# A change to a kernel

A Trainium2 kernel in raw Bass. Each change is traced through the code before it is run; then its result is given, and at the end why.

## The inputs

From the reference program:

~~~python
kernel_name = 'mk_flamingo_gated_d1_seqx_r4_9b02d5'
~~~

The reference program's inputs, by name, type and shape:

~~~text
x: float32 [1, 2048, 256]
ctx_1024: float32 [1, 1601, 256]
g_xattn: float32 [1]
g_ffn: float32 [1]
L0_xattn_ln_l_w: float32 [256]
L0_xattn_ln_l_b: float32 [256]
L0_xattn_ln_c_w: float32 [256]
L0_xattn_ln_c_b: float32 [256]
L0_xattn_Wq: float32 [256, 1024]
L0_xattn_Wkv: float32 [256, 2048]
L0_xattn_Wo: float32 [1024, 256]
L0_xattn_bo: float32 [256]
L0_ffn_w_gate: float32 [768, 256]
L0_ffn_w_up: float32 [768, 256]
L0_ffn_w_down: float32 [256, 768]
~~~

## The kernel

This version passes the check below. Parts that the changes do not touch are left out, as marked.

~~~python
from contextlib import ExitStack
import concourse.bass as bass
from concourse import mybir
ALU = mybir.AluOpType
ACT = mybir.ActivationFunctionType
AX_X = mybir.AxisListType.X
F32 = mybir.dt.float32
F32R = mybir.dt.float32r
I16 = mybir.dt.int16
I32 = mybir.dt.int32
U16T = mybir.dt.uint16
P = 128
N, S, DM = 2048, 1601, 256
H, DH = 16, 64
FF = 768
QB = 32
KT = DM // P
PAIRS = H // 2
NB = 512
NBS = N // NB
NT = N // P
# ... lines 22 to 28 left out
LN3 = ST + NT
# ... lines 30 to 32 left out
ORDER = [(t // NBS, t % NBS) for t in range(SEGS - 2 * NBS)]
# ... lines 34 to 44 left out
CLIP = 11.0
EXP_LO, EXP_HI = 1.6701700790245659e-05, 59874.14171519782
MAGIC = 12582912.0
QMAX = 32767.0
ROOT_MAGIC = 1597463007.0
NEWTON = 3
WMAX = 7.0
U16 = 65536.0
FT = FF // P
WBLK = FF // QB
FC = 2 * NB
# ... lines 56 to 61 stand in the diff
    return min(NB, KEYS - b * NB)
def steps_of(t):
    return FULL + (t + 1) % 2
def tiles_to(t, st=0):
    return (2 * FULL + 1) * (t // 2) + (FULL + 1) * (t % 2) + st
def sums_to(t, n=0):
    return FULL * t + n
def sums_after(t, st):
    if t % 2 == 0:
        return sums_to(t, max(st, 1)) if st < FULL else sums_to(t + 1, 2)
    return sums_to(t, 1 if st < 2 else st + 1)
# ... lines 73 to 90 left out
def kv_blocks(t):
    if t < SEGS - 2 * NBS:
        return [(t // NBS + 1, t % NBS)] if t else [(1, 0)]
    return {WT0 - 3: [(PAIRS - 1, 0)], WT0 - 2: [(PAIRS - 1, 1)], WT0 - 1: [(PAIRS - 1, 2), (PAIRS - 1, 3)]}.get(t, [])
def turn_of(t):
    return next((i for i, segs in enumerate(DENS) if t in segs), None)
def turn_in(t):
    return next((i for i, segs in enumerate(DENS) if segs[-1] == t - 1), None)
# ... lines 99 to 140 left out
def attention_ffn(nc, x, ctx_rows, g_xattn, g_ffn, ln_l_w, ln_l_b, ln_c_w, ln_c_b,
# ... lines 142 to 145 left out
    with ExitStack() as ctx:
        def sb(name, shape, dt=F32, stack=ctx):
            return stack.enter_context(nc.sbuf_tensor(name, shape, dt))
        def sem(name):
            return ctx.enter_context(nc.semaphore(name))
        xacc = sb("xacc", [P, NT, DM])
# ... lines 152 to 160 left out
        mv = sb("mv", [P, LN3 + NT, 2])
        lnt = sb("lnt", [P, 4, LN3 + NT])
        fst = sb("fst", [P, 6, 32])
        peak = sb("peak", [P, 2])
        peak_i = sb("peak_i", [P, 1], I16)
# ... lines 166 to 168 left out
        wdT = sb("wdT", [P, 2, FT, DM], F32R)
# ... lines 170 to 172 left out
        wgu = sb("wgu", [P, 2, 2, KT, FF], F32R)
        with ExitStack() as att:
            latT = sb("latT", [P, KT, N], stack=att)
# ... lines 176 to 194 left out
            wo_raw = sb("wo_raw", [P, 2, DM], stack=att)
            wo_g = sb("wo_g", [P, 2, DM], stack=att)
# ... lines 197 to 200 left out
            cblocks = [e_flat[:, 4 * 2 * NB:5 * 2 * NB], acc[:, 1, :, :].rearrange("p h n -> p (h n)"),
                       acc[:, 2, :, :].rearrange("p h n -> p (h n)"), e_flat[:, 5 * 2 * NB:5 * 2 * NB + DM]]
            cblocks = [a.rearrange("p (t d) -> p t d", d=DM) for a in cblocks]
        with ExitStack() as ffn:
            fsc = sb("fsc", [P, 5, 4], stack=ffn)
            fmax = sb("fmax", [P, 5, 2], stack=ffn)
            pre = sb("pre", [P, 5], stack=ffn)
            warm = sb("warm", [P, 1], stack=ffn)
            gt = sb("gt", [P, FT, N], stack=ffn)
            gi_more = sb("gi_more", [P, 2, 2, NB], I16, stack=ffn)
            with ExitStack() as first:
                hT = sb("hT", [P, 2, KT, N], F32R, stack=first)
# ... lines 213 to 224 stand in the diff
        ps = ctx.enter_context(psum)
        ps_s, ps_o, ps_m = ps[:, 0:4, :], ps[:, 4:6, :], ps[:, 6:8, :]
        sc = ps_s.rearrange("p (a h) n -> p a h n", h=2)
        in_ctx, in_x = [sem(f"in_ctx{b}") for b in range(SB)], [sem(f"in_x{b}") for b in range(NBS)]
        in_small, in_w = sem("in_small"), sem("in_w")
        w_loaded = [sem("w_loaded0"), sem("w_loaded1")]
        ident_zero, ident_done = sem("ident_zero"), sem("ident_done")
        dve_chain = sem("dve_chain")
        ctx_norm, lat_norm, lat_root, lat_pool = sem("ctx_norm"), sem("lat_norm"), sem("lat_root"), sem("lat_pool")
        w_inverse, w_scaled, w_round, w_quant = sem("w_inverse"), sem("w_scaled"), sem("w_round"), sem("w_quant")
        tanh_done, wo_scaled, bias_added, bias_scaled = sem("tanh_done"), sem("wo_scaled"), sem("bias_added"), sem("bias_scaled")
        in_wq, in_wkv = sem("in_wq"), sem("in_wkv")
        kvl_stored, klb_landed, vl_landed, wl_mult, wl_done = sem("kvl_stored"), sem("klb_landed"), sem("vl_landed"), sem("wl_mult"), sem("wl_done")
        el_exp, el_clip, el_stored, el_cols_landed = sem("el_exp"), sem("el_clip"), sem("el_stored"), sem("el_cols_landed")
        ebc_landed, el_spread_landed, den_whole, o_fixed, o_part = sem("ebc_landed"), sem("el_spread_landed"), sem("den_whole"), sem("o_fixed"), sem("o_part")
        job_ready = [sem("job_ready0"), sem("job_ready1")]
        job_taken = [sem("job_taken0"), sem("job_taken1")]
        w_high = sem("w_high")
        scores_ready, exp_done, clip_done, pv_done = sem("scores_ready"), sem("exp_done"), sem("clip_done"), sem("pv_done")
        summed = sem("summed")
        o_half, o_out = sem("o_half"), sem("o_out")
# ... lines 246 to 251 stand in the diff
        f1_ready, f1_out = sem("f1_ready"), sem("f1_out")
        gi_scalar, peak_gi, peak_sig, peak_su = sem("gi_scalar"), sem("peak_gi"), sem("peak_sig"), sem("peak_su")
        gi_done, sig_done, su_done = sem("gi_done"), sem("sig_done"), sem("su_done")
        gs_done, gq_done, ui_done, ui_pool, o_done = sem("gs_done"), sem("gq_done"), sem("ui_done"), sem("ui_pool"), sem("o_done")
        oi_done, o_high, o_low = sem("oi_done"), sem("o_high"), sem("o_low")
        f2_ready, f2_out, stored = sem("f2_ready"), sem("f2_out"), sem("stored")
        block = ctx.enter_context(nc.Block())
        def await_job(eng, key, seg=None):
            eng.wait_ge(job_ready[bank_of(key)], place_of(key, seg) + 1)
        def await_taken(eng, key, seg=None):
            eng.wait_ge(job_taken[bank_of(key)], place_of(key, seg) + 1)
        def await_all_taken(eng, keys, seg=None):
            for bank in range(2):
                mine = [key for key in keys if bank_of(key) == bank]
                if mine:
                    await_taken(eng, max(mine, key=JOBS.get), seg)
# ... lines 268 to 270 left out
        def chunk(a, e):
            f, b = 2 * (e // NBS), e % NBS
            return a[:, f:f + 2, b * NB:(b + 1) * NB]
        def h_piece(j):
            return hi16[:, j * NB:(j + 1) * NB]
        def f1_place(c):
            m, c = divmod(c, FT * NBS)
            return m, c // (2 * NBS) * 2 + c % 2, c // 2 % NBS
        def w_at(m, part, j):
            if m == 2:
                return wdT[:, part, :, :].rearrange("p f d -> p (f d)")[:, j * NB:(j + 1) * NB]
            return wgu[:, m, part, :, :].rearrange("p k f -> p (k f)")[:, j * NB:(j + 1) * NB]
        def gi_at(e):
            return (gi, gi_more)[e % GI_BUFS // 2][:, e % 2, :, :]
        def gi_by_scalar(e):
            return e % 3 == 2
        def await_ui(eng, e):
            if e < 2:
                eng.wait_ge(ui_pool, e + 1)
            else:
                eng.wait_ge(ui_done, e - 1)
        @block.sync
        def _(sp):
# ... lines 294 to 296 left out
            def load_x(b):
                sp.dma_start(xacc[:, 4 * b:4 * b + 4, :],
# ... lines 299 to 301 left out
            for n, a in enumerate((ln_l_w, ln_l_b, ln_c_w, ln_c_b)):
# ... lines 303 to 305 left out
            sp.dma_start(bo_t[:, :], bo.rearrange("(a n) -> a n", a=1).to_broadcast([P, DM])).then_inc(in_small, 16)
            def load_pair(p, parity):
                for n, (w, at) in enumerate(((Wq, 0), (Wkv, 0), (Wkv, H * DH))):
                    sp.dma_start(wst[:, parity, n, :, :],
                                 w[:, bass.ds(P * p + at, P)].rearrange("(k q) n -> q k n", q=P)).then_inc(w_loaded[parity], 16)
# ... lines 311 to 398 left out
            sp.wait_ge(stored, 16 * (GROUPS + 1))
        @block.gpsimd
        def _(pool):
# ... lines 402 to 407 left out
            pool.tensor_scalar(bo_t[:, :], bo_t[:, :], tg[:, 0:1], None, ALU.mult).then_inc(bias_scaled, 1)
            pool.wait_ge(bias_scaled, 1)
            pool.wait_ge(lat_root, 1)
            for t in range(4, NT):
                n = lat_at(t)
                pool.tensor_scalar(z[:, t, :], xacc[:, t, :], lnt[:, 1, n:n + 1], lnt[:, 3, n:n + 1],
                                   ALU.mult, ALU.add).then_inc(lat_pool, 1)
            pool.wait_ge(lat_norm, 4)
            pool.wait_ge(lat_pool, NT - 4)
            def run(seg):
                t0 = seg.t0
                p, b = ORDER[t0]
                if b == 0:
# ... lines 421 to 423 left out
                    pool.tensor_tensor(wo_g[:, p % 2, :], wo_raw[:, p % 2, :], tg[:, 0:1].to_broadcast([P, DM]),
                                       ALU.mult).then_inc(wo_scaled, 1)
            segments(pool, run)
            for e in range(FCH):
# ... lines 428 to 430 left out
                pool.tensor_scalar(su[:, e % 2, :, :], sg[:, e % 2, :, :], U16, 1.0, ALU.mult, ALU.mult).then_inc(su_done, 1)
                if e == 1:
                    pool.wait_ge(peak_sig, 1)
                    pool.tensor_scalar(peak_u[:, :], peak[:, 1:2], U16, 1.0, ALU.mult, ALU.mult).then_inc(peak_su, 1)
            pool.wait_ge(scale_done, 3)
            for e in range(2):
                pool.tensor_scalar(chunk(ui, e), chunk(up, e), fsc[:, 2, 2:3], 1.0, ALU.mult, ALU.mult).then_inc(ui_pool, 1)
        @block.scalar
        def _(act):
            act.wait_ge(in_small, 16 * 7)
            nc.scalar.activation(tg[:, :], gates[:, :], ACT.Tanh).then_inc(tanh_done, 1)
            def take_T(key, dst, n, w):
                k = key[2]
                await_job(act, key)
                nc.scalar.activation(dst[:, k, key[1] * NB:key[1] * NB + w], ps_m[:, bank_of(key), 0:w], ACT.Identity,
                                     bias=cols[:, n + 1, k:k + 1], scale=cols[:, n, k:k + 1]).then_inc(job_taken[bank_of(key)], 1)
# ... lines 447 to 487 left out
            def h_normalise(t):
                n = LN3 + t
                nc.scalar.activation(z[:, t, :], xacc[:, t, :], ACT.Identity,
                                     bias=lnt[:, 3, n:n + 1], scale=lnt[:, 1, n:n + 1]).then_inc(h_norm, 1)
# ... lines 492 to 506 left out
            def el_take():
# ... lines 508 to 510 left out
                nc.scalar.activation(el_one[:, :], ps_m[:, bank_of(key), :], ACT.Exp,
                                     scale=float(DH) ** -0.5).then_inc(job_taken[bank_of(key)], 1)
            def run(seg):
                t0 = seg.t0
                for st in range(steps_of(t0)):
# ... lines 516 to 520 left out
                    nc.scalar.activation(e_buf[:, g % E_BUFS, :, :], sc[:, g % 2, :, :], ACT.Exp,
                                         scale=float(DH) ** -0.5).then_inc(exp_done, 1)
# ... lines 523 to 544 left out
                    if st == 2:
# ... lines 546 to 554 left out
                        for m, j in WT_AT.get(t0, []):
# ... lines 556 to 568 left out
            for n in range(NT - NBS, NT - NBS + 2):
                h_normalise(n)
            nc.scalar.activation(warm[:, :], ones[:, 0:1], ACT.Sigmoid)
            act.wait_ge(scale_done, 1)
            for j in range(KT * NBS):
                k, b = j % KT, j // KT
                if k == 0:
                    act.wait_ge(hT_ready, max(j, 6) + 1)
                    nc.scalar.activation(h_piece(j), ps[:, j, :], ACT.Copy, scale=fsc[:, 0, 2:3]).then_inc(h_int_a, 1)
                act.wait_ge((h_int_a, h_int_v)[k], b + 1)
                nc.scalar.copy(hT[:, 0, k, b * NB:(b + 1) * NB], h_piece(j)).then_inc(h_high, 1)
            half = FT * NBS
# ... lines 581 to 586 stand in the diff
            for e in range(FCH):
                if e == 0:
                    act.wait_ge(scale_done, 2)
                    act.wait_ge(h_low, KT * NBS)
                if e >= 2:
                    act.wait_ge(su_done, e - 1)
                if gi_by_scalar(e):
                    act.wait_ge(gi_scalar, e // 3 + 1)
                else:
                    act.wait_ge(gi_done, e - e // 3 + 1)
                nc.scalar.activation(sg[:, e % 2, :, :], gi_at(e), ACT.Sigmoid, scale=fsc[:, 1, 1:2]).then_inc(sig_done, 1)
                if e == 1:
                    act.wait_ge(peak_gi, 1)
                    nc.scalar.activation(peak[:, 1:2], peak_i[:, :], ACT.Sigmoid, scale=fsc[:, 1, 1:2]).then_inc(peak_sig, 1)
                f1_take(half + 2 * e)
                f1_take(half + 2 * e + 1)
                if gi_by_scalar(e + 1) and e + 1 < FCH:
                    if e + 1 >= GI_BUFS:
                        act.wait_ge(gs_done, e + 2 - GI_BUFS)
# ... lines 606 to 617 stand in the diff
            for g in range(1, GROUPS):
                act.wait_ge(oi_done, g + 2)
# ... lines 620 to 625 stand in the diff
            def link(ins):
                chain[0] += 1
                ins.then_inc(dve_chain, 1)
                dve.wait_ge(dve_chain, chain[0])
            def moments(at, src, ready=None):
                for n, a in enumerate(src):
                    if ready and n in ready:
                        dve.wait_ge(ready[n], 16)
                    ins = dve.bn_stats(stats[0:a.shape[0], at + n, :], a)
                link(ins)
                for n, a in enumerate(src):
                    ins = dve.bn_aggr(mv[0:a.shape[0], at + n, :], stats[0:a.shape[0], at + n, :])
                link(ins)
            def inverse_root(*spans):
                for first, end, c1, c0 in spans:
                    ins = dve.tensor_scalar(lnt[:, 0, first:end], mv[:, first:end, 1], c1, c0, ALU.mult, ALU.add)
                link(ins)
                a, y, u = (lnt[:, j, spans[0][0]:spans[-1][1]] for j in range(3))
                link(dve.tensor_scalar(y.bitcast(I32), a.bitcast(I32), 1, None, ALU.logical_shift_right))
                link(dve.tensor_scalar(y.bitcast(I32), y.bitcast(I32), -1.0, ROOT_MAGIC, ALU.mult, ALU.add))
                for _ in range(NEWTON):
                    link(dve.tensor_tensor(u, y, y, ALU.mult))
                    link(dve.scalar_tensor_tensor(out=u, in0=u, scalar=-0.5, in1=a, op0=ALU.mult, op1=ALU.mult))
                    link(dve.scalar_tensor_tensor(out=y, in0=u, scalar=1.5, in1=y, op0=ALU.add, op1=ALU.mult))
            def normalise(at, src, dst, done):
                for n, (a, b) in enumerate(zip(src, dst)):
                    r = a.shape[0]
                    dve.tensor_scalar(b, a, mv[0:r, at + n, 0:1], lnt[0:r, 1, at + n:at + n + 1],
                                      ALU.subtract, ALU.mult).then_inc(done, 1)
            def top(dst, src):
                return dve.tensor_reduce(dst, src, AX_X, ALU.max, apply_absolute_value=True)
            def root_step(first, end, k):
                dve.wait_ge(dve_chain, chain[0])
                a, y, u, m = (lnt[:, j, first:end] for j in range(4))
                if k == 0:
                    ins = dve.tensor_scalar(a, mv[:, first:end, 1], 1.0, EPS, ALU.mult, ALU.add)
                elif k == 1:
                    ins = dve.tensor_scalar(y.bitcast(I32), a.bitcast(I32), 1, None, ALU.logical_shift_right)
                elif k == 2:
                    ins = dve.tensor_scalar(y.bitcast(I32), y.bitcast(I32), -1.0, ROOT_MAGIC, ALU.mult, ALU.add)
                elif k == 3 + 3 * NEWTON:
                    dve.scalar_tensor_tensor(out=m, in0=mv[:, first:end, 0], scalar=-1.0, in1=y,
                                             op0=ALU.mult, op1=ALU.mult).then_inc(h_root, 1)
                    return
                elif k % 3 == 0:
                    ins = dve.tensor_tensor(u, y, y, ALU.mult)
                elif k % 3 == 1:
                    ins = dve.scalar_tensor_tensor(out=u, in0=u, scalar=-0.5, in1=a, op0=ALU.mult, op1=ALU.mult)
                else:
                    ins = dve.scalar_tensor_tensor(out=y, in0=u, scalar=1.5, in1=y, op0=ALU.add, op1=ALU.mult)
# ... lines 676 to 679 left out
            def h_tops(b):
                dve.wait_ge(h_norm, 4 * b + 4)
                top(fst[:, 0, 2 * b:2 * b + 2],
                    z[:, 4 * b:4 * b + 4, :].rearrange("p (a t) d -> p a (t d)", a=2)).then_inc(h_top, 1)
            def norm_piece(t0, st, place):
                if (t0, st, place) in ((SEGS - 3, 4, 1), (SEGS - 2, 4, 1), (SEGS - 1, 3, 1)):
                    b = t0 - (SEGS - 3)
                    for half in range(2):
                        await_taken(dve, ("y", t0 - 2, half))
# ... lines 689 to 712 left out
            def first_norms(st):
# ... lines 714 to 716 left out
                if st == 1:
                    moments(lat_at(8), lrows[8:], {0: in_x[2], 4: in_x[3]})
                    inverse_root((lat_at(4), LN3, *twice))
                    dve.scalar_tensor_tensor(out=lnt[:, 3, lat_at(4):LN3], in0=mv[:, lat_at(4):LN3, 0], scalar=-1.0,
                                             in1=lnt[:, 1, lat_at(4):LN3], op0=ALU.mult, op1=ALU.mult).then_inc(lat_root, 1)
# ... lines 722 to 728 left out
            def w_integers(n):
                w = PREP[n]
                dve.wait_ge(w_scaled, n + 1)
                dve.tensor_scalar(wpiece[w], wpiece[w], MAGIC, MAGIC, ALU.add, ALU.subtract).then_inc(w_round, 1)
# ... lines 733 to 737 left out
            def w_multiply(n, row, ready, done):
# ... lines 739 to 741 left out
                dve.tensor_tensor(blocks, blocks, wsc[:, w, row, :].unsqueeze(2).to_broadcast([P, WBLK, QB]),
                                  ALU.mult).then_inc(done, 1)
            def add_e(seg, st):
# ... lines 745 to 752 left out
                dve.tensor_tensor(acc[:, t0 % 3, :, :], a, e_buf[:, tiles_to(t0, st) % E_BUFS, :, :], ALU.add).then_inc(summed, 1)
            def by_rows(t, st):
                return t == SEGS - 1 and ROWS_AT <= st < ROWS_AT + 2
            def add_shared(t):
# ... lines 757 to 761 left out
                dve.tensor_tensor(a, a, e_buf[rows, tiles_to(even, FULL) % E_BUFS, :, :], ALU.add).then_inc(summed, 1)
            def w_last_key(k):
                dve.wait_ge(klb_landed, 16)
                dve.wait_ge(in_wq, 16)
                dve.tensor_tensor(wq_all[:, k, :], wq_all[:, k, :], ebc[:, :, :].rearrange("p a n -> p (a n)"), ALU.mult).then_inc(wl_mult, 1)
            def w_last_key_sum(k):
                dve.wait_ge(wl_mult, k + 1)
                dve.tensor_reduce(wl[:, k, 0:H], wq_all[:, k, :].rearrange("p (h d) -> p h d", d=DH), AX_X, ALU.add).then_inc(wl_done, 1)
# ... lines 770 to 772 left out
            def add_bias(b):
                dve.wait_ge(bias_scaled, 1)
                dve.wait_ge(lat_pool, NT - 4)
                rows = xacc[:, 4 * b:4 * b + 4, :]
                dve.tensor_tensor(rows, rows, bo_t[:, :].unsqueeze(1).to_broadcast([P, 4, DM]), ALU.add).then_inc(bias_added, 1)
            def invert_spread(i):
# ... lines 779 to 781 left out
                dve.tensor_tensor(den_spread[0:rows, :], den_spread[0:rows, :], el_spread[0:rows, :], ALU.add).then_inc(den_whole, 1)
                dve.wait_ge(den_whole, i + 1)
                dve.reciprocal(inv_spread[0:rows, :], den_spread[0:rows, :]).then_inc(inv_done, 1)
            def add_last_key(t, j):
# ... lines 786 to 789 left out
                dve.scalar_tensor_tensor(out=oT[:, t % 5, :], in0=ebc[:, j, :], scalar=vl[:, p:p + 1], in1=oT[:, t % 5, :],
                                         op0=ALU.mult, op1=ALU.add).then_inc(o_fixed, 1)
            def scale_out(seg, t):
# ... lines 793 to 795 left out
                dve.tensor_tensor(oT[:, t % 5, :], oT[:, t % 5, :], rden[:, DENS[i].index(t), :], ALU.mult).then_inc(norm_done, 1)
            def join_part(t):
# ... lines 798 to 802 left out
                dve.tensor_tensor(oT[:, t % 5, :], ps_o[:, 0, :], oT[:, t % 5, :], ALU.add).then_inc(o_part, 1)
            def join_out(t):
# ... lines 805 to 808 left out
                dve.tensor_tensor(oT[:, t % 5, :], ps_o[:, 1, :], oT[:, t % 5, :], ALU.add).then_inc(o_out, 1)
            def add_y(seg, t, half):
                key = ("y", t, half)
                n0 = 4 * ORDER[t][1] + 2 * half
# ... lines 813 to 815 left out
                dst = xacc[:, n0:n0 + 2, :]
                dve.tensor_tensor(dst, ps_m[:, bank_of(key), :].rearrange("p (t d) -> p t d", d=DM), dst,
                                  ALU.add).then_inc(job_taken[bank_of(key)], 1)
            def run(seg):
                t0 = seg.t0
                for st in range(steps_of(t0)):
# ... lines 822 to 859 left out
                    if st == 2:
                        for m, j in WT_AT.get(t0, []):
# ... lines 862 to 872 left out
                        add_last_key(t0 - 1, 0)
                        if t0 == SEGS - 1:
                            add_last_key(t0, 1)
                    if st == 2 and t0 % 2:
                        add_shared(t0)
                    norm_piece(t0, st, 1)
            segments(dve, run)
            t = SEGS - 1
            add_e(Seg(t), FULL - 1)
            scale_out(Seg(t), t - 1)
# ... lines 883 to 893 stand in the diff
            for part in range(2):
                link(dve.tensor_tensor(el_cols[:, :, :], ps_m[:, den_bank, 2 * NBS * part:2 * NBS * part + 2 * NBS]
# ... lines 896 to 901 stand in the diff
                for h in range(2):
                    for q in (2 * half, 2 * half + 1):
                        dve.wait_ge(y_last_taken, (2 if h == 0 else 2 + 4 * half + q % 2 + 1))
                        dve.scalar_tensor_tensor(out=xacc[:, n + q, :], in0=ps[:, 2 + 2 * h + half, DM * (q % 2):DM * (q % 2) + DM],
                                                 scalar=inv_last[:, h, q:q + 1], in1=xacc[:, n + q, :],
                                                 op0=ALU.mult, op1=ALU.add).then_inc(y_last_taken, 1)
            dve.wait_ge(y_last_taken, 2 + 2 * NBS)
# ... lines 909 to 918 stand in the diff
                link(top(most, ps[:, 7, 0:P * w].rearrange("p (w q) -> p w q", q=P)))
                link(dve.scalar_tensor_tensor(out=raw, in0=most, scalar=1.0 / QMAX, in1=real, op0=ALU.mult, op1=ALU.mult))
                link(dve.tensor_scalar(scale, raw, 1e-12, None, ALU.max))
# ... lines 922 to 935 stand in the diff
                    h_integers(j + 3)
                dve.wait_ge(h_high, j + 1)
                dve.tensor_tensor(hT[:, 1, k, b * NB:(b + 1) * NB], h_piece(j),
                                  hT[:, 0, k, b * NB:(b + 1) * NB].bitcast(F32), ALU.subtract).then_inc(h_low, 1)
            pieces = FT * NBS
            def f1_top(m, e):
                dve.wait_ge(f1_out, pieces * m + 2 * e + 2)
                return top(fst[:, 1 + m, 2 * e:2 * e + 2], chunk((gt, up)[m], e))
            def gate_peak(e):
                return dve.tensor_reduce(fst[:, 5, 2 * e:2 * e + 2], chunk(gt, e), AX_X, ALU.max)
            def gate_integers(e):
                if e >= GI_BUFS:
# ... lines 948 to 963 stand in the diff
            for e in range(FCH):
# ... lines 965 to 990 stand in the diff
            def out_integers(g, r0=0, r1=DM):
# ... lines 992 to 997 stand in the diff
                dve.wait_ge(o_high, g + 2)
                dve.wait_ge(oi_done, g + 2)
                dve.tensor_tensor(ohl[:, g % 2, 1, :, :], oi[:, g % 2, :, :], ohl[:, g % 2, 0, :, :].bitcast(F32),
# ... lines 1001 to 1006 stand in the diff
            def last_result(m):
                g = GROUPS - 1
                dve.wait_ge(f2_ready, g + 1 + m)
                dve.scalar_tensor_tensor(out=z[:, 2 * g + m, :], in0=ps[:, (g + m) % 4, 0:DM], scalar=fsc[:, 4, 3:4],
                                         in1=xacc[:, 2 * g + m, :], op0=ALU.mult, op1=ALU.add).then_inc(f2_out, 1)
            for m in range(2):
                out_integers(0, P * m, P * m + P)
            for g in range(GROUPS):
                if g + 1 < GROUPS:
                    out_integers(g + 1)
# ... lines 1017 to 1019 left out
            result(GROUPS - 2)
# ... lines 1021 to 1023 left out
        def _(pe):
# ... lines 1025 to 1029 left out
            def transposes(key, tiles, apart=P):
                bank = bank_free(key)
                for i, (r, src) in enumerate(tiles):
                    ins = pe.transpose(bank[:, apart * i:apart * i + r], src, ident[0:r, 0:r])
                ins.then_inc(job_ready[bank_of(key)], 1)
            def q_job(seg, t, at):
                bank = bank_free(("q", t), seg)
                pe.wait_ge(w_loaded[at[0]], at[1])
# ... lines 1038 to 1040 left out
                for k in range(KT):
                    ins = pe.matmul(bank, wst[:, at[0], 0, k, :], latT[:, k, b * NB:(b + 1) * NB], start=(k == 0), stop=(k == KT - 1))
                ins.then_inc(job_ready[bank_of(("q", t))], 1)
            def k_job(seg, p, b, at):
                key, w = ("k", p, b), cols_of(b)
                bank = bank_free(key, seg)
                pe.wait_ge(w_loaded[at[0]], at[1])
                if p == 0:
                    await_all_taken(pe, [("cT", b, k) for k in range(KT)])
                for k in range(KT):
                    ins = pe.matmul(bank[:, 0:w], wst[:, at[0], 1, k, :], ctxT[:, k, b * NB:b * NB + w], start=(k == 0), stop=(k == KT - 1))
                ins.then_inc(job_ready[bank_of(key)], 1)
            def v_job(seg, p, b, at):
                key = ("v", p, b)
                bank = bank_free(key, seg)
                for i, st in enumerate(range(4 * b, min(4 * b + 4, ST))):
                    for k in range(KT):
                        ins = pe.matmul(bank[:, P * i:P * i + P], ctxT[:, k, P * st:P * st + P], wst[:, at[0], 2, k, :],
                                        start=(k == 0), stop=(k == KT - 1))
                ins.then_inc(job_ready[bank_of(key)], 1)
            def den_job(seg, segs):
                bank = bank_free(("den", segs[0]), seg)
                pe.wait_ge(summed, sums_to(segs[-1] + 1))
                for j, t in enumerate(segs):
                    for h in range(2):
                        at = QB * (2 * j + h)
                        ins = pe.matmul(bank[at:at + QB, :], ones[:, 0:QB], acc[:, t % 3, h, :], start=True, stop=True)
                ins.then_inc(job_ready[bank_of(("den", segs[0]))], 1)
            def rows_job(t, st):
                bank = bank_free(("rows",))
                for j in range(2):
                    for h in range(2):
                        at = QB * (2 * j + h)
# ... lines 1074 to 1076 left out
            def den_last():
                t = SEGS - 1
                bank = bank_free(("den", t))
                await_taken(pe, ("rows",))
                for q in range(NBS):
                    pe.matmul(bank[:, 2 * (NBS + q):2 * (NBS + q) + 2], den_row[:, P * q:P * q + P], pick[:, :], start=True, stop=True)
                pe.wait_ge(summed, sums_to(t + 1) - 2)
                for q in range(NBS):
                    for h in range(2):
                        ins = pe.matmul(bank[:, 2 * q + h:2 * q + h + 1], acc[:, t % 3, h, P * q:P * q + P], ones[:, 0:1],
                                        start=True, stop=True)
                ins.then_inc(job_ready[bank_of(("den", t))], 1)
            def y_job(seg, t, half):
# ... lines 1090 to 1095 left out
                for m in range(2):
                    n0 = P * (2 * half + m)
                    ins = pe.matmul(bank[:, DM * m:DM * m + DM], oT[:, t % 5, n0:n0 + P], wo_g[:, p % 2, :], start=True, stop=True)
                ins.then_inc(job_ready[bank_of(key)], 1)
            def y_last(t, half):
                pe.wait_ge(norm_done, SEGS - 1)
                pe.wait_ge(exp_done, tiles_to(SEGS))
                for m in range(2):
                    n0 = P * (2 * half + m)
                    ins = pe.matmul(ps_s[:, half, DM * m:DM * m + DM], oT[:, t % 5, n0:n0 + P], wo_g[:, ORDER[t][0] % 2, :],
                                    start=True, stop=True)
                ins.then_inc(y_last_ready, 1)
            def y_heads(t, half):
                pe.wait_ge(o_out, SEGS)
                for m in range(2):
                    n0 = P * (2 * half + m)
# ... lines 1112 to 1214 left out
            def w_transposes(key):
                _, m, j = key
                pe.wait_ge(w_quant, 2 * TURNED.index(m) + 2)
                tiles = []
                for n in range(4 * j, 4 * j + 4):
                    if m < 2:
                        k, f = n // FT, n % FT
                        at = DM * (FT * m + f) + P * k
                        tiles.append((P, zf[:, at:at + P]))
# ... lines 1224 to 1227 left out
            def run(seg):
                t0 = seg.t0
                steps = steps_of(t0)
                for st in range(steps):
# ... lines 1232 to 1238 left out
                    for key in [k for at, k in segment_jobs(t0) if at == st]:
# ... lines 1240 to 1254 left out
                        elif kind == "kvl":
                            kvl_job()
                        elif kind == "el":
                            el_job()
                        else:
                            w_transposes(key)
                    values(seg, st)
                    if t0 == SEGS - 1 and st == ROWS_AT + 1:
                        rows_job(t0, ROWS_AT)
            segments(pe, run)
            end = Seg(SEGS)
# ... lines 1266 to 1274 stand in the diff
            keep_clock(0, 11)
            def spread_max(n, w, turn):
                if turn:
                    pe.wait_ge(scale_done, turn)
                pe.wait_ge(col_ready, turn + 1)
                for j in range(w):
                    ins = pe.matmul(ps[:, 7, P * j:P * j + P], fsc[:, n + j, 0:1].to_broadcast([P, P]), ident[:, :],
                                    start=True, stop=True)
                ins.then_inc(spread_ready, 1)
            def split(out_ap, lhs, rhs, first, last):
                for n, (i, j) in enumerate(((0, 0), (0, 1), (1, 0))):
                    ins = pe.matmul(out_ap, lhs(i), rhs(j), start=(first and n == 0), stop=(last and n == 2))
                return ins
            pe.wait_ge(y_last_taken, 2 + 2 * NBS)
            for j in range(KT * NBS):
                k, b = j % KT, j // KT
                if j == KT * NBS - 2:
                    keep_clock(7, 10)
                if j == KT * NBS - 1:
# ... lines 1294 to 1307 stand in the diff
                if c < 7:
                    pe.wait_ge((h_int_a, h_int_v)[c % 2], c // 2 + 1)
                else:
                    pe.wait_ge(f1_out, c - 6)
                for k in range(KT):
                    ins = split(ps[:, c % 7, :], lambda i: wgu[:, m, i, k, P * f:P * f + P],
                                lambda j: hT[:, j, k, b * NB:(b + 1) * NB], k == 0, k == KT - 1)
                ins.then_inc(f1_ready, 1)
                if c == half + 1:
                    spread_max(1, 1, 1)
            keep_clock(7, 12)
            for turn, n, w in ((2, 2, 2), (3, 4, 1)):
                if turn == 3:
                    pe.wait_ge(o_done, FCH - 1)
                    keep_clock(6, 9)
                spread_max(n, w, turn)
            keep_clock(6, 10)
            def down(out_ap, g, m, i, weights, first, last):
                for f in range(FT):
                    for n, j in enumerate(weights):
                        ins = pe.matmul(out_ap, ohl[:, g % 2, i, f, P * m:P * m + P], wdT[:, j, f, :],
                                        start=(first and f == 0 and n == 0), stop=(last and f == FT - 1 and n == len(weights) - 1))
                return ins
            for g in range(GROUPS):
                bank = [ps[:, g % 4, DM * m:DM * m + DM] for m in range(2)]
# ... lines 1333 to 1344 left out
                if g == GROUPS - 1:
                    bank[1] = ps[:, (g + 1) % 4, 0:DM]
                for m in range(2):
                    if g == GROUPS - 1 and m == 1:
# ... lines 1349 to 1351 left out
                    if g == GROUPS - 1 and m == 0:
# ... lines 1353 to 1371 left out
~~~

## The check

Each version is built for the chip and then run in the instruction-level simulator with its race detector on. The run must end, and the outputs must be finite and agree with the reference within bounds. A version can fail by a data race, a semaphore race, a deadlock, NaN or inf, wrong values, a read of memory that it has not written, or a refusal by the build. The simulator fills memory that was never written with NaN and refuses most reads of bytes that still belong to an earlier tile.

## Change 1, to the kernel above

~~~diff
--- before.py
+++ after.py
@@ -56,6 +56,10 @@
 FCH = FT * N // FC
 GROUPS = NT // 2
 GI_BUFS = 4
+LATE = NBS - 1
+BY_BLOCK = [e for e in range(FCH) if e % NBS != LATE] + [e for e in range(FCH) if e % NBS == LATE]
+SIGNED = FCH - FCH // NBS
+SIGNED_AT = {2: (0, 1, 2), 3: (3, 4), 4: (5,)}
 def rows_of(st):
     return P if st < ST - 1 else SLAST
 def cols_of(b):
@@ -213,12 +217,14 @@
                 up = sb("up", [P, FT, N], stack=first)
             ui = sb("ui", [P, FT, N], I16, stack=ffn)
             sb("pad2", [P, (2 * KT * N - FT * N // 2)], stack=ffn)
-            ohl = sb("ohl", [P, 2, 2, FT, DM], F32R, stack=ffn)
+            ohl_rows = sb("ohl_rows", [P, 4, N], F32R, stack=ffn)
+            ohl = ohl_rows[:, :, 0:FT * DM].rearrange("p (g i) (f d) -> p g i f d", g=2, f=FT)
             oi = sb("oi", [P, 2, FT, DM], I16, stack=ffn)
         zf = z[:, :, :].rearrange("p t d -> p (t d)")
         hi16 = zf[:, 0:N].bitcast(I16)
         sg = zf[:, 0:2 * FC].rearrange("p (a f n) -> p a f n", a=2, f=2)
         gi = zf[:, 2 * FC:3 * FC].bitcast(I16).rearrange("p (a f n) -> p a f n", a=2, f=2)
+        g_signed = zf[:, 2 * FC:2 * FC + FT * NB // 2].bitcast(I16).rearrange("p (f n) -> p f n", f=FT)
         su = zf[:, 3 * FC:4 * FC].bitcast(U16T).rearrange("p (a f n) -> p a f n", a=2, f=2)
         wpiece = [zf[:, FF * n:FF * n + FF] for n in range(5)] + [wdown1[:, :]]
         psum = nc.psum_tensor("ps", [P, 8, NB], F32)
@@ -246,6 +252,7 @@
         den_landed, inv_done, inv_stored, inv_landed = sem("den_landed"), sem("inv_done"), sem("inv_stored"), sem("inv_landed")
         norm_done, heads_ready = sem("norm_done"), sem("heads_ready")
         y_last_ready, y_last_taken = sem("y_last_ready"), sem("y_last_taken")
+        h_tail, signed_done, last_top = sem("h_tail"), sem("signed_done"), sem("last_top")
         h_norm, h_root, h_top, hT_ready, h_int_a, h_int_v, h_high, h_low = sem("h_norm"), sem("h_root"), sem("h_top"), sem("hT_ready"), sem("h_int_a"), sem("h_int_v"), sem("h_high"), sem("h_low")
         col_ready, spread_ready = sem("col_ready"), sem("spread_ready")
         scale_done = sem("scale_done")
@@ -581,6 +588,8 @@
             def f1_take(c):
                 m, f, b = f1_place(c)
                 act.wait_ge(f1_ready, c + 1)
+                if c == FT * NBS - 1:
+                    act.wait_ge(last_top, 1)
                 nc.scalar.copy((gt, up)[m][:, f, b * NB:(b + 1) * NB], ps[:, c % 7, :]).then_inc(f1_out, 1)
             for c in range(half):
                 f1_take(c)
@@ -606,12 +615,22 @@
                     nc.scalar.activation(gi_at(e + 1), chunk(gt, e + 1), ACT.Copy,
                                          scale=fsc[:, 1, 2:3]).then_inc(gi_scalar, 1)
             act.wait_ge(scale_done, 3)
-            for e in range(FCH):
-                if e >= 2:
-                    nc.scalar.activation(chunk(ui, e), chunk(up, e), ACT.Copy, scale=fsc[:, 2, 2:3]).then_inc(ui_done, 1)
-                if e >= GI_BUFS:
-                    act.wait_ge(o_done, e + 1 - GI_BUFS)
-                nc.scalar.activation(gi_at(e), chunk(gt, e), ACT.Copy, scale=fsc[:, 3, 2:3]).then_inc(gq_done, 1)
+            for n, e in enumerate(BY_BLOCK):
+                form = ACT.Copy if n < SIGNED else ACT.Abs
+                if n >= 2:
+                    nc.scalar.activation(chunk(ui, e), chunk(up, e), form, scale=fsc[:, 2, 2:3]).then_inc(ui_done, 1)
+                if n >= GI_BUFS:
+                    act.wait_ge(o_done, n + 1 - GI_BUFS)
+                nc.scalar.activation(gi_at(n), chunk(gt, e), form, scale=fsc[:, 3, 2:3]).then_inc(gq_done, 1)
+            def signed_integers(n):
+                f = n // 2 * 2
+                act.wait_ge(o_done, FCH)
+                if n % 2 == 0:
+                    ins = nc.scalar.activation(g_signed[:, f:f + 2, :], chunk(gt, BY_BLOCK[SIGNED + n // 2]), ACT.Copy, scale=fsc[:, 3, 2:3])
+                else:
+                    e = BY_BLOCK[SIGNED + n // 2]
+                    ins = nc.scalar.activation(chunk(ui, e), chunk(up, e), ACT.Copy, scale=fsc[:, 2, 2:3])
+                ins.then_inc(signed_done, 1)
             for m in range(2):
                 act.wait_ge(oi_done, m + 1)
                 nc.scalar.copy(ohl[:, 0, 0, :, P * m:P * m + P], oi[:, 0, :, P * m:P * m + P]).then_inc(o_high, 1)
@@ -620,6 +639,8 @@
                 if g >= 2:
                     act.wait_ge(f2_ready, g - 1)
                 nc.scalar.copy(ohl[:, g % 2, 0, :, :], oi[:, g % 2, :, :]).then_inc(o_high, 1)
+                for n in SIGNED_AT.get(g, ()):
+                    signed_integers(n)
         @block.vector
         def _(dve):
             chain = [0]
@@ -883,11 +904,8 @@
             join_part(t)
             join_out(t)
             n, at = NT - NBS, LN3 + NT - NBS
-            for half in range(2):
-                dst = xacc[:, n + 2 * half:n + 2 * half + 2, :]
-                dve.wait_ge(y_last_ready, half + 1)
-                dve.tensor_tensor(dst, ps_s[:, half, :].rearrange("p (t d) -> p t d", d=DM), dst, ALU.add).then_inc(y_last_taken, 1)
             h_tops(NBS - 2)
+            dve.memset(pre[:, :], 1.0).then_inc(h_top, 1)
             den_bank = bank_of(("den", t))
             await_job(dve, ("den", t))
             dve.wait_ge(el_cols_landed, 32)
@@ -896,6 +914,10 @@
                                        .rearrange("p (q h) -> p h q", h=2), el_cols[:, :, :], ALU.add))
             dve.reciprocal(inv_last[:, :, :].rearrange("p h q -> p (h q)"),
                            el_cols[:, :, :].rearrange("p h q -> p (h q)")).then_inc(job_taken[den_bank], 1)
+            for half in range(2):
+                dst = xacc[:, n + 2 * half:n + 2 * half + 2, :]
+                dve.wait_ge(y_last_ready, half + 1)
+                dve.tensor_tensor(dst, ps_s[:, half, :].rearrange("p (t d) -> p t d", d=DM), dst, ALU.add).then_inc(y_last_taken, 1)
             await_taken(dve, ("den", t))
             for half in range(2):
                 dve.wait_ge(heads_ready, half + 1)
@@ -909,10 +931,15 @@
             moments(at, [xacc[:, t, :] for t in range(n, NT)])
             for k in range(4 + 3 * NEWTON):
                 root_step(at, at + NBS, k)
-            normalise(at + 2, [xacc[:, n + 2, :], xacc[:, n + 3, :]], [z[:, n + 2, :], z[:, n + 3, :]], h_norm)
-            h_tops(NBS - 1)
-            def scale_of(n, w, pieces, turn):
+            normalise(at + 2, [xacc[:, n + 2, :], xacc[:, n + 3, :]], [z[:, n + 2, :], z[:, n + 3, :]], h_tail)
+            dve.wait_ge(h_tail, 2)
+            top(fst[:, 0, 2 * NBS - 1:2 * NBS], z[:, n + 2:n + 4, :].rearrange("p t d -> p (t d)"))
+            dve.wait_ge(h_norm, NT - 2)
+            top(fst[:, 0, 2 * NBS - 2:2 * NBS - 1], z[:, n:n + 2, :].rearrange("p t d -> p (t d)")).then_inc(h_top, 1)
+            def scale_of(n, w, pieces, turn, between=None):
                 top(fsc[:, n:n + w, 0], fst[:, n:n + w, 0:pieces]).then_inc(col_ready, 1)
+                if between:
+                    between()
                 dve.wait_ge(spread_ready, turn + 1)
                 real, most, raw = pre[:, n:n + w], fmax[:, n:n + w, 0], fmax[:, n:n + w, 1]
                 scale, inverse = fsc[:, n:n + w, 1], fsc[:, n:n + w, 2]
@@ -922,14 +949,13 @@
                 link(dve.reciprocal(inverse, scale))
                 dve.tensor_tensor(inverse, inverse, real, ALU.mult).then_inc(scale_done, 1)
                 dve.wait_ge(scale_done, turn + 1)
-            dve.memset(pre[:, :], 1.0).then_inc(h_top, 1)
             dve.wait_ge(h_top, NBS + 1)
             scale_of(0, 1, 2 * NBS, 0)
-            link(dve.tensor_scalar(pre[:, 1:3], pre[:, 1:3], fsc[:, 0, 1:2], None, ALU.mult))
             def h_integers(j):
                 dve.wait_ge(hT_ready, max(j, 6) + 1)
                 dve.tensor_scalar(h_piece(j), ps[:, j, :], fsc[:, 0, 2:3], None, ALU.mult).then_inc(h_int_v, 1)
             h_integers(1)
+            link(dve.tensor_scalar(pre[:, 1:3], pre[:, 1:3], fsc[:, 0, 1:2], None, ALU.mult))
             for j in range(KT * NBS):
                 k, b = j % KT, j // KT
                 if k == 0 and b + 1 < NBS:
@@ -948,16 +974,23 @@
                     dve.wait_ge(gs_done, e + 1 - GI_BUFS)
                 dve.tensor_scalar(gi_at(e), chunk(gt, e), fsc[:, 1, 2:3], None, ALU.mult).then_inc(gi_done, 1)
             dve.memset(fst[:, 3, :], 0.0)
-            for e in range(FCH):
-                ins = f1_top(0, e)
-                if 0 < e < FCH - 1:
+            dve.memset(fst[:, 4, :], 0.0)
+            for e in range(FCH - 1):
+                f1_top(0, e)
+                if 0 < e < FCH - 2:
                     gate_peak(e - 1)
-            link(ins)
-            scale_of(1, 1, pieces, 1)
+            _, f, b = f1_place(pieces - 2)
+            dve.wait_ge(f1_out, pieces - 1)
+            top(fst[:, 1, pieces - 2:pieces - 1], gt[:, f, b * NB:b * NB + NB])
+            dve.wait_ge(f1_ready, pieces)
+            top(fst[:, 1, pieces - 1:pieces], ps[:, (pieces - 1) % 7, :]).then_inc(last_top, 1)
+            dve.wait_ge(last_top, 1)
+            scale_of(1, 1, pieces, 1, lambda: gate_peak(FCH - 3))
             link(dve.tensor_scalar(pre[:, 3:4], fsc[:, 1, 1:2], 1.0 / U16, None, ALU.mult))
             gate_integers(0)
             gate_integers(1)
             gate_peak(FCH - 2)
+            dve.wait_ge(f1_out, pieces)
             link(gate_peak(FCH - 1))
             link(dve.tensor_reduce(peak[:, 0:1], fst[:, 5, 0:pieces], AX_X, ALU.max))
             dve.tensor_scalar(peak_i[:, :], peak[:, 0:1], fsc[:, 1, 2:3], None, ALU.mult).then_inc(peak_gi, 1)
@@ -965,26 +998,34 @@
                 dve.wait_ge(su_done, e + 1)
                 dve.tensor_tensor_reduce(chunk(gt, e), gi_at(e), su[:, e % 2, :, :], -1.0, 0.0, ALU.mult, ALU.max,
                                          fst[:, 3, e:e + 1]).then_inc(gs_done, 1)
-                if e + 3 < FCH and not gi_by_scalar(e + 3):
+                if 2 <= e < FCH - 3 and not gi_by_scalar(e + 3):
                     gate_integers(e + 3)
                 if e == 2:
                     dve.wait_ge(peak_gi, 1)
                     dve.wait_ge(peak_su, 1)
                     dve.tensor_tensor(fst[:, 3, FCH:FCH + 1], peak_i[:, :], peak_u[:, :], ALU.mult)
                 ins = f1_top(1, e)
+                if e < 2 and not gi_by_scalar(e + 3):
+                    gate_integers(e + 3)
             dve.wait_ge(gs_done, FCH)
             link(ins)
             scale_of(2, 2, pieces, 2)
             link(dve.tensor_tensor(pre[:, 4:5], fsc[:, 3, 1:2], fsc[:, 2, 1:2], ALU.mult))
-            for e in range(FCH):
-                dve.wait_ge(gq_done, e + 1)
-                await_ui(dve, e)
-                dve.tensor_tensor(chunk(gt, e), gi_at(e), chunk(ui, e), ALU.mult).then_inc(o_done, 1)
-                if e >= 1:
-                    dve.wait_ge(o_done, e)
-                    top(fst[:, 4, 2 * e - 2:2 * e], chunk(gt, e - 1))
+            for n, e in enumerate(BY_BLOCK):
+                dve.wait_ge(gq_done, n + 1)
+                await_ui(dve, n)
+                if n < SIGNED:
+                    dve.tensor_tensor(chunk(gt, e), gi_at(n), chunk(ui, e), ALU.mult).then_inc(o_done, 1)
+                else:
+                    dve.wait_ge(o_done, n - 1)
+                    dve.tensor_tensor_reduce(sg[:, n % 2, :, :], gi_at(n), chunk(ui, e), 1.0, 0.0, ALU.mult, ALU.max,
+                                             fst[:, 4, 2 * e:2 * e + 1]).then_inc(o_done, 1)
+                if 1 <= n <= SIGNED:
+                    last = BY_BLOCK[n - 1]
+                    dve.wait_ge(o_done, n)
+                    ins = top(fst[:, 4, 2 * last:2 * last + 2], chunk(gt, last))
             dve.wait_ge(o_done, FCH)
-            link(top(fst[:, 4, pieces - 2:pieces], chunk(gt, FCH - 1)))
+            link(ins)
             scale_of(4, 1, pieces, 3)
             link(dve.scalar_tensor_tensor(out=fsc[:, 4, 3:4], in0=fsc[:, 4, 1:2], scalar=-1.0, in1=tg[:, 1:2],
                                           op0=ALU.mult, op1=ALU.mult))
@@ -992,6 +1033,12 @@
                 if g >= 2:
                     dve.wait_ge(o_high, g)
                     dve.wait_ge(o_low, g - 1)
+                if DM * g >= NB * LATE:
+                    dve.wait_ge(signed_done, FT)
+                    n0 = DM * g - NB * LATE
+                    dve.scalar_tensor_tensor(out=oi[:, g % 2, :, :], in0=g_signed[:, :, n0:n0 + DM], scalar=fsc[:, 4, 2:3],
+                                             in1=ui[:, :, DM * g:DM * g + DM], op0=ALU.mult, op1=ALU.mult).then_inc(oi_done, 1)
+                    return
                 dve.tensor_scalar(oi[:, g % 2, :, r0:r1], gt[:, :, DM * g + r0:DM * g + r1], fsc[:, 4, 2:3], None,
                                   ALU.mult).then_inc(oi_done, 1)
             def out_low(g):
@@ -1001,6 +1048,8 @@
                                   ALU.subtract).then_inc(o_low, 1)
             def result(g):
                 dve.wait_ge(f2_ready, g + 1)
+                if g >= GROUPS // 2:
+                    dve.wait_ge(oi_done, GROUPS + 1)
                 dve.scalar_tensor_tensor(out=z[:, 2 * g:2 * g + 2, :], in0=ps[:, g % 4, :].rearrange("p (t d) -> p t d", d=DM),
                                          scalar=fsc[:, 4, 3:4], in1=xacc[:, 2 * g:2 * g + 2, :],
                                          op0=ALU.mult, op1=ALU.add).then_inc(f2_out, 1)
@@ -1266,9 +1315,9 @@
             def keep_clock(bank, n):
                 for _ in range(n):
                     pe.matmul(ps[:, bank, NB - P:NB], ident[:, :], ident[:, :], start=True, stop=True)
+            den_last()
             y_last(SEGS - 2, 0)
             y_last(SEGS - 2, 1)
-            den_last()
             y_heads(SEGS - 1, 0)
             y_heads(SEGS - 1, 1)
             pe.wait_ge(y_last_taken, 2)
@@ -1294,14 +1343,29 @@
                     keep_clock(7, 4)
                     spread_max(0, 1, 0)
                     pe.wait_ge(scale_done, 1)
-                pe.wait_ge(h_norm, 4 * b + 4)
+                pe.wait_ge(h_norm, min(4 * b + 4, NT - 2))
+                if b == NBS - 1:
+                    pe.wait_ge(h_tail, 2)
                 for i in range(4):
                     ins = pe.transpose(ps[:, j, P * i:P * i + P], z[:, 4 * b + i, P * k:P * k + P], ident[:, :])
                 ins.then_inc(hT_ready, 1)
             pe.wait_ge(h_int_a, 1)
-            keep_clock(0, 8)
+            keep_clock(0, 5)
             half = FT * NBS
-            for c in range(2 * half):
+            def first_gates():
+                pe.wait_ge(h_high, KT)
+                for c in range(2):
+                    pe.wait_ge((h_int_a, h_int_v)[c], 1)
+                    for k in range(KT):
+                        for i in range(2):
+                            pe.matmul(ps[:, c, :], wgu[:, 0, i, k, P * c:P * c + P], hT[:, 0, k, 0:NB], start=(k == 0 and i == 0), stop=False)
+                pe.wait_ge(h_low, KT)
+                for c in range(2):
+                    for k in range(KT):
+                        ins = pe.matmul(ps[:, c, :], wgu[:, 0, 0, k, P * c:P * c + P], hT[:, 1, k, 0:NB], start=False, stop=(k == KT - 1))
+                    ins.then_inc(f1_ready, 1)
+            first_gates()
+            for c in range(2, 2 * half):
                 m, f, b = f1_place(c)
                 if c < 2 * NBS and c % 2 == 0:
                     pe.wait_ge(h_low, KT * b + KT)
~~~

### Trace

1. The hunks in order.
 - Constants: LATE=3, BY_BLOCK, SIGNED=12-12//4=9, SIGNED_AT.
 - Buffers: `ohl` becomes a view of `ohl_rows` [P,4,2048]; `g_signed` is a view of `zf`. New semaphores are `h_tail`, `signed_done` and `last_top`.
 - ACT: `f1_take(23)` waits on `last_top`; the ui/gi loop follows BY_BLOCK with Abs for n>=9; `signed_integers` is added.
 - DVE: the `pre` memset and the `den` work come earlier and the y_last adds later. The tail tops, `h_integers(1)`, the gate tops, `gate_integers`, the product loop, `out_integers` and `result` change.
 - PE: `den_last` moves first, the `h_norm` wait is split, and `first_gates` is added.

2. Layout. hT takes 2*2*2048=8192 floats and up follows with 6*2048. `ui` (6144 floats) plus `pad2` (2048) also gives 8192, so `ohl_rows` starts where up starts. Its four rows lie on up rows 0..3, and only columns 0:1536 are used (6*256=1536). `oi` is 3072 int16 = 1536 floats, on up row 4, columns 0:1536. Does any of this overwrite the up values that `signed_integers` still reads? It reads block 3, columns 1536:2048, of rows up to 5, so no byte is shared. Here 8192+1536=9728 is below up's 12288, so the footprint does not grow.

3. `g_signed` covers zf[2048:3584], the whole of gi and half of su. ACT writes it after `act.wait_ge(o_done, FCH)`. The last gi reader is product n=11, the twelfth `o_done`; the su readers finished at `gs_done` 12, before that loop. Parts n=0,2,4 use e=3,7,11 and fill f=0:2, 2:4, 4:6, each [P,2,512]. All six rows are written before `signed_done` reaches 6.

4. `result(g)` writes zf[512g:512g+512], which meets `g_signed` from g=4. It waits for `oi_done` 9. Increments are two for group 0 and one for each of groups 1..7, total 9. Does result(4) come before out_integers(7) on DVE, making a hang? Lines 1017 to 1019 are left out. `result(GROUPS - 2)`, that is result(6), stands after the loop, so the eight-trip loop issues results 0..5, consistent with a lag of two. Then result(4) falls in trip g=6, after out_integers(7). A lag of one would issue result(6) twice, so the count closes this as far as printed lines reach.

5. ACT and DVE in the down loop. out_integers(6) comes in DVE trip 5 and needs `signed_done` 6, which ACT finishes in its g=4 trip. That trip needs `oi_done` 6 (out_integers(4), already issued) and `f2_ready` 3. Neither depends on out_integers(6), so no cycle forms.

6. Product loop. BY_BLOCK is 0,1,2,4,5,6,8,9,10,3,7,11. Pool's first two ui chunks are still 0 and 1. For n=2 DVE waits ui_done 1; for n=11, 10; ACT's increments match. Slot reuse at n=4 waits o_done 1, and at n=11, o_done 8, which covers product n-4. For n>=9 the result goes to `sg[:, n%2]`, leaving gt block 3 intact; n=11 waits o_done 10, covering n=9's write. Pool's reads of sg ended at su_done 12, which DVE waited for.

7. Maxima. For n>=9 only fst[4, 2e] is written; does 2e+1 hold NaN? `dve.memset(fst[:, 4, :], 0.0)` fills it. Both Abs operands are non-negative, so max from 0 gives the absolute peak. The last top is at n=9 for BY_BLOCK[8], after o_done 9; `link(ins)` attaches to it, and the three reductions are covered by o_done 12.

8. Signed result: (g*inverse)*ui replaces (g*ui)*inverse. The fp32 rounding order differs only slightly. out_integers 6 and 7 use n0=0 and 256, matching ui columns 1536 and 1792. The Trainium skill (ScalarE: Activation LUTs) says abs is filler in every table set, so Abs needs no missing table.

9. Gate tops. c=22 is gt f=4, b=3, after f1_out 23. c=23 is read from bank 23%7=2 after f1_ready 24. ACT would read that same bank: the Trainium skill (PSUM page) says two readers of one bank and quadrant collide. `act.wait_ge(last_top, 1)` orders them. PE rewrites bank 2 at c=30, after f1_out 24. Meanwhile ACT's c=22 uses bank 1.

10. scale_done 2 no longer implies f1_out 24; could ACT read gt piece 23 too early? Its only read of chunk 11 in that loop, at e=10, waits gs_done 8, and DVE waited `f1_out, pieces` before any gs product. Peaks: the loop does 0..8, `between` does 9, then 10 and 11; all are issued before the final reduction. gate_integers 3 and 4 now follow f1_top(1,0) and (1,1), needing f1_out 26 and 28. ACT produces these in trips e=0 and e=1, which need only gi_done 2 and peak_gi. No cycle.

11. Tail. ACT brings h_norm to 14, DVE brings h_tail to 2. PE asks for h_norm 4, 8, 12, then 14 with h_tail 2. Tops write fst[0,7] and fst[0,6]. h_top: blocks 0,1,2, memset and final make 5=NBS+1. `pre` lies on early bytes of latT; the memset follows `join_out(t)` and the norms. Its waits are in left-out lines, but the q matmuls precede the values it consumes on PE's queue.

12. PE `den_last` first: it waits for rows taken and sums_to(32)-2, both earlier on the other queues than DVE's y_last adds. DVE then waits for den before y_last_ready, in the same order as PE. The heads still wait y_last_taken 2 before reusing xacc.

13. `first_gates`: banks 0 and 1 each get start once, at k=0, i=0, and stop at the low part's k=1. The terms are (0,0), (1,0), (0,1), the same three as `split`. Waits h_high 2, h_int_a 1, h_int_v 1 and h_low 2 cover operands and banks. keep_clock(0,5) precedes the start in bank 0. The loop resumes at c=2 with h_low 4.

14. Forecast: no fault was found. The riskiest access is ACT's late read of up block 3 beneath the ohl and oi views, closed by the row stride N and the 0:FT*DM column limit. The result(4) wait is the next, closed by the placement of `result(GROUPS - 2)`. A pass is expected.

Verdict before the run: it passes the check (chance of passing: 82 in 100).

### Result

The version passed the check. It also gave the right result on a Trainium2 chip.

## Why change 1 passed

A near version failed with a data race:

~~~text
RaceCondition: Single-core race (core 0)
WRITE(z) without proper synchronization with prior op WRITE(z) which is DVE instruction #1377, but this WRITE is only synchronized with DVE instructions through #1375.
Prior Instruction I-5984 : DVE TENSOR_TENSOR_REDUCE_MULT_MAX wait:S[ui_done]>=8 out=[dt.float32@z_set+1024:[[4096, 128], [1, 1024]], dt.float32@fst_set+134:[[192, 128], [1, 1]]] in=[dt.int16@z_set+5120:[[8192, 128], [1, 1024]], dt.int16@ui_set+1536:[[12288, 128], [2048, 2], [1, 512]], 0, 1] isa_opcode=175 verify=True op_name=TENSOR_TENSOR_REDUCE_MULT_MAX rd1_en=True subdim=0 shape=CustomDveShape.STT imm2=0.0 row=1 perf_max=0 stateful=False 
[cut]
~~~

From that version to this one:

~~~diff
--- before.py
+++ after.py
@@ -218,5 +218,6 @@
             ui = sb("ui", [P, FT, N], I16, stack=ffn)
             sb("pad2", [P, (2 * KT * N - FT * N // 2)], stack=ffn)
-            ohl = sb("ohl", [P, 2, 2, FT, DM], F32R, stack=ffn)
+            ohl_rows = sb("ohl_rows", [P, 4, N], F32R, stack=ffn)
+            ohl = ohl_rows[:, :, 0:FT * DM].rearrange("p (g i) (f d) -> p g i f d", g=2, f=FT)
             oi = sb("oi", [P, 2, FT, DM], I16, stack=ffn)
         zf = z[:, :, :].rearrange("p t d -> p (t d)")
@@ -1017,4 +1018,5 @@
                     dve.tensor_tensor(chunk(gt, e), gi_at(n), chunk(ui, e), ALU.mult).then_inc(o_done, 1)
                 else:
+                    dve.wait_ge(o_done, n - 1)
                     dve.tensor_tensor_reduce(sg[:, n % 2, :, :], gi_at(n), chunk(ui, e), 1.0, 0.0, ALU.mult, ALU.max,
                                              fst[:, 4, 2 * e:2 * e + 1]).then_inc(o_done, 1)
@@ -1047,4 +1049,6 @@
             def result(g):
                 dve.wait_ge(f2_ready, g + 1)
+                if g >= GROUPS // 2:
+                    dve.wait_ge(oi_done, GROUPS + 1)
                 dve.scalar_tensor_tensor(out=z[:, 2 * g:2 * g + 2, :], in0=ps[:, g % 4, :].rearrange("p (t d) -> p t d", d=DM),
                                          scalar=fsc[:, 4, 3:4], in1=xacc[:, 2 * g:2 * g + 2, :],
~~~

The most fragile place is the scratch output `sg[:, n % 2, :, :]` of the last three products. It has two slots, and n=9 and n=11 both write slot 1. `dve.wait_ge(o_done, n - 1)` keeps it right: at n=11 it asks for 10, and the tenth increment is n=9's own.

The near version lacks that line. Its message names the prior write: `z_set+1024` is slot 1 of `sg`, `ui_done]>=8` is n=9, ui offset 1536 is chunk 3, and `fst_set+134` is 4*32+2*3. The later write is not named; by elimination it is n=11, since after n=9 no other write to slot 1 stands before `dve.wait_ge(o_done, FCH)`. "Only synchronized … through #1375" fits: #1375 is likely the product of n=8, whose increment the top at n=9 awaits as `o_done` 9. The other waits reaching n=11, `gq_done` 12 (behind ACT's `o_done` 8) and `ui_done` 10, do not cover n=9.

The rule comes from the message: two writes of one DVE queue to the same bytes need a wait that covers the first, or an explicit drain, between them. The Trainium skill calls the queue strict FIFO (PSUM page) and its DRAIN no visibility fence (VectorE page). Nothing printed reads those scratch products afterwards, so harm on the chip from this race is unlikely; no chip run of the near version is shown. Its packed `ohl` would also have overwritten part of `up` block 3 before `signed_integers` reads it, a separate fault that this message does not report.

The trace in hindsight. The forecast was right. Step 6 decided it: "n=11 waits o_done 10, covering n=9's write" is what the near version's message tests. Step 14 ranked other accesses above it.

Step 3 is false in "The last gi reader is product n=11": `gi_at(11)` is `gi_more`, since 11%4//2=1. The last reader of `gi` is n=9, and `o_done` 12 still covers it. Step 10 is false in "need only gi_done 2 and peak_gi": those trips also wait for `scale_done` 2, `h_low` 8 and `f1_ready` up to 28. No cycle follows. Step 11's "and the norms" holds only for the first three blocks: the memset now stands before the last block's moments and normalise.

Step 4 inferred the lag of `result`, whose calls in the loop are left out; steps 11 and 12 also rest partly on such lines. The pass settles those doubts for the simulator, and the chip run gave right values.

To carry over. When a rotating scratch slot becomes the output of several instructions on one DVE queue, check that each reuse waits for a completion count that covers the write that last used that slot, or has an explicit drain between them, even if nobody reads the scratch.
